# A change to a kernel

A Trainium2 kernel in raw Bass. Each change is traced through the code before it is run; then its result is given, and at the end why.

## The inputs

From the reference program:

~~~python
kernel_name = 'mk_pixart_resid_d4_seqx_r8_5d45a4'
~~~

The reference program's inputs, by name, type and shape:

~~~text
x: float32 [4, 512, 128]
cond_1024: float32 [4, 128]
ctx_1024: float32 [4, 77, 128]
mask_BxS_bf0: bool [4, 512]
mask_BxS2_bf0: bool [4, 77]
L0_xcond_q_mu: float32 [1, 1, 128]
L0_xcond_q_logsig: float32 [1, 1, 128]
L0_xcond_lnkv_g: float32 [128]
L0_xcond_lnkv_b: float32 [128]
L0_xcond_lnq_g: float32 [128]
L0_xcond_lnq_b: float32 [128]
L0_xcond_lnm_g: float32 [128]
L0_xcond_lnm_b: float32 [128]
L0_xcond_lnp_g: float32 [128]
L0_xcond_lnp_b: float32 [128]
L0_xcond_wk: float32 [128, 128]
L0_xcond_bk: float32 [128]
L0_xcond_wv: float32 [128, 128]
L0_xcond_bv: float32 [128]
L0_xcond_wq: float32 [128, 128]
L0_xcond_bq: float32 [128]
L0_xcond_wu: float32 [128, 128]
L0_xcond_bu: float32 [128]
L0_xcond_w1: float32 [128, 128]
L0_xcond_b1: float32 [128]
L0_xcond_w2: float32 [128, 128]
L0_xcond_b2: float32 [128]
L0_ffn_uzman_embeddings: float32 [8, 128]
L0_ffn_W1: float32 [8, 128, 512]
L0_ffn_b1: float32 [8, 512]
L0_ffn_W2: float32 [8, 512, 128]
L0_ffn_b2: float32 [8, 128]
L0_ffn_onbellek_durumu: float32 [8]
L1_xcond_ln1_w: float32 [128]
L1_xcond_ln1_b: float32 [128]
L1_xcond_ln2_w: float32 [128]
L1_xcond_ln2_b: float32 [128]
L1_xcond_Wq: float32 [1024, 128]
L1_xcond_Wkv: float32 [2048, 128]
L1_xcond_Wo: float32 [128, 1024]
L1_ffn_W1: float32 [8, 128, 512]
L1_ffn_W2: float32 [8, 512, 128]
L1_ffn_Wg: float32 [128, 8]
L1_ffn_bg: float32 [8]
L2_xcond_attn1_wq: float32 [128, 1024]
L2_xcond_attn1_wk: float32 [128, 1024]
L2_xcond_attn1_wv: float32 [128, 1024]
L2_xcond_attn1_wo: float32 [1024, 128]
L2_xcond_attn1_bo: float32 [128]
L2_xcond_attn2_wq: float32 [128, 1024]
L2_xcond_attn2_wk: float32 [128, 1024]
L2_xcond_attn2_wv: float32 [128, 1024]
L2_xcond_attn2_wo: float32 [1024, 128]
L2_xcond_attn2_bo: float32 [128]
L2_xcond_ff_w1: float32 [128, 1024]
L2_xcond_ff_b1: float32 [1024]
L2_xcond_ff_w2: float32 [512, 128]
L2_xcond_ff_b2: float32 [128]
L2_xcond_norm1_w: float32 [128, 256]
L2_xcond_norm1_b: float32 [256]
L2_xcond_norm2_w: float32 [128, 256]
L2_xcond_norm2_b: float32 [256]
L2_xcond_norm3_w: float32 [128, 256]
L2_xcond_norm3_b: float32 [256]
L2_ffn_gate_w: float32 [16, 128]
L2_ffn_gate_b: float32 [16]
L2_ffn_We1: float32 [16, 128, 64]
L2_ffn_be1: float32 [16, 64]
L2_ffn_We2: float32 [16, 64, 128]
L2_ffn_be2: float32 [16, 128]
L2_ffn_We3: float32 [16, 128, 64]
L2_ffn_be3: float32 [16, 64]
L2_ffn_ws1: float32 [128, 128]
L2_ffn_bs1: float32 [128]
L2_ffn_ws2: float32 [128, 128]
L2_ffn_bs2: float32 [128]
L2_ffn_ws3: float32 [128, 128]
L2_ffn_bs3: float32 [128]
L3_xcond_n1_w: float32 [6, 256, 128]
L3_xcond_n1_b: float32 [6, 256]
L3_xcond_n2_w: float32 [6, 256, 128]
L3_xcond_n2_b: float32 [6, 256]
L3_xcond_n3_w: float32 [6, 256, 128]
L3_xcond_n3_b: float32 [6, 256]
L3_xcond_qkv_w: float32 [6, 384, 128]
L3_xcond_so_w: float32 [6, 128, 128]
L3_xcond_cq_w: float32 [6, 128, 128]
L3_xcond_ck_w: float32 [6, 128, 128]
L3_xcond_cv_w: float32 [6, 128, 128]
L3_xcond_co_w: float32 [6, 128, 128]
L3_xcond_f1_w: float32 [6, 512, 128]
L3_xcond_f1_b: float32 [6, 512]
L3_xcond_f2_w: float32 [6, 128, 512]
L3_xcond_f2_b: float32 [6, 128]
L3_ffn_w_router: float32 [128]
L3_ffn_W1: float32 [128, 512]
L3_ffn_b1: float32 [512]
L3_ffn_W2: float32 [512, 128]
L3_ffn_b2: float32 [128]
~~~

## The kernel

This version passes the check below. Parts that the changes do not touch are left out, as marked.

~~~python
import numpy as np
from contextlib import ExitStack
import concourse.bass as bass
from concourse import mybir
from concourse.alu_op_type import AluOpType as ALU
F32 = mybir.dt.float32
BF = mybir.dt.bfloat16
I32 = mybir.dt.int32
U32 = mybir.dt.uint32
U8 = mybir.dt.uint8
ACT = mybir.ActivationFunctionType
AX = mybir.AxisListType.X
NB, NCTX, NL = 4, 77, 6
# ... lines 14 to 38 left out
    def __call__(self, key=None, free=()):
# ... lines 40 to 50 left out
    def at(self, key):
        return self.value(self.tab.get(key, 0))
# ... lines 53 to 55 left out
    def wait_ge(self, sem, value):
        if value > self.seen.get(sem.name, 0):
            self.e.wait_ge(sem, value)
            self.seen[sem.name] = value
class Use:
    known = False
    def __init__(self, ap, before=(), t=0.0, parts=None):
        self.ap, self.before, self.freed, self.t, self.parts = ap, before, [], t, parts
    def clear(self):
        r = []
        for u in self.before:
            if u.before:
                assert u.freed or not Use.known, "a buffer is taken whose use does not end"
                r += [s.value(n) for s, n in u.freed]
        return r
class Bufs:
    def __init__(self, aps):
        self.free = [Use(a) for a in aps]
    def ready(self, n):
        return sorted(u.t for u in self.free)[n - 1] if len(self.free) >= n else None
    def take(self):
        prev = min(self.free, key=lambda u: u.t)
        self.free.remove(prev)
        return Use(prev.ap, prev.parts or [prev])
    def give(self, u, t=0.0):
        u.t = t
        self.free.append(u)
# ... lines 83 to 86 left out
        u.parts = last
# ... lines 88 to 99 left out
        free = [k for k in range(len(self.aps)) if not self.held[k]]
# ... lines 101 to 104 left out
        u.at = (k,)
# ... lines 106 to 118 left out
        return min((t for t, _ in self.times()), default=None)
# ... lines 120 to 122 left out
        u.at = (k, k + 1)
# ... lines 124 to 137 left out
        u.at = (k,)
# ... lines 139 to 142 left out
class Want:
    def __init__(self, chain, bufs=(), after=0.0, bulk=False):
        self.chain, self.bufs, self.after, self.bulk = chain, bufs, after, bulk
        self.kind = "".join(step[0] for step in chain) + ("b" if bulk else "")
# ... lines 147 to 154 left out
        self.bias = o["bias"]
# ... lines 156 to 164 left out
    def emit(self, *step):
        self.order.append(step)
    def spawn(self, gen, owner=None):
        self.live.append([gen, None, None, owner])
# ... lines 169 to 235 left out
class Count:
    def then_inc(self, *a):
        return self
# ... lines 239 to 243 left out
    def value_load(self, *a, **k):
        return 0
def build(nc, d, out):
    ctx = ExitStack()
    with ctx:
        def sb(name, shape, dt=F32):
            return ctx.enter_context(nc.sbuf_tensor(name, shape, dt))[tuple(slice(None) for _ in shape)]
        T, A, V, G = (Sem(nc, ctx, n) for n in ("pe", "act", "dve", "pool"))
        chan = {}
        def D(name):
            if name not in chan:
                chan[name] = Sem(nc, ctx, name, 16)
            return chan[name]
# ... lines 257 to 263 left out
        RT = sb("RT", [128, 16])
# ... lines 265 to 267 left out
        EQS = sb("EQS", [128, 128])
        EN = sb("EN", [8, 132])
        ONB = sb("ONB", [128, 8])
# ... lines 271 to 273 left out
        wA = sb("wA", [128, WA_COLS])
        wB = sb("wB", [128, WB_COLS])
# ... lines 276 to 283 left out
        def view(area, cols):
            r, o = {}, 0
            for name, width in cols:
# ... lines 287 to 296 stand in the diff
            pass
# ... lines 298 to 301 left out
        slots = [[nc.dram_tensor(f"{n}{i}", (2944, 128), F32, kind="Internal").ap() for n in ("zslots", "yslots")] for i in range(2)]
# ... lines 303 to 323 left out
            c.ar = sb(n + "ar", [128, ARENA])
# ... lines 325 to 359 left out
        for c in cos:
            a, o = c.ar, [9712]
            def small(n, o=o, a=a):
                o[0] += n
# ... lines 364 to 378 stand in the diff
                r.over, r.upto = (wide[:, 64 * k:64 * k + 64].rearrange("p (a b) -> p a b", a=8) for k in range(2))
                r.past = wide[:, 0:8 * nk].rearrange("p (k e) -> p k e", k=nk)
                r.own, r.ids = own_[:, 0:nk], ids[:, 0:nk].bitcast(I32)
                r.blocks, r.ends, r.base = (share[:, 8 * k:8 * k + 8] for k in range(3))
                r.rank = rank.rearrange("p (t e) -> p t e", t=8)
# ... lines 384 to 390 stand in the diff
        for c in cos:
            e, o = Co(), [2300]
            def cut(n, o=o, a=c.ar):
# ... lines 394 to 398 left out
            e.y, e.z, e.zT, e.ring = cut4(512, 4), Bufs([cut4(512, 4)]), Bufs([cut(512)]), Bufs([cut(512)])
            e.st, e.mv, e.ve, e.rs, e.sm = cut4(24, 4), cut4(8, 4), cut(4), cut(4), cut4(768, 12)
# ... lines 401 to 406 stand in the diff
        cx = Co()
        cx.st, cx.mv = (cos[0].ar[:, o:o + 4 * k].rearrange("p (t d) -> p t d", t=4) for o, k in ((10000, 6), (10024, 2)))
        cx.ve, cx.rs = cos[0].ar[:, 10032:10036], cos[0].ar[:, 10036:10040]
# ... lines 410 to 433 left out
        for e in six:
            f, o = Co(), [4960 * (e.i // 2)]
            def own(n, o=o, a=cos[e.i % 2].ar):
# ... lines 437 to 472 left out
        def j4(ap, j, n=128):
            return ap[:, n * j:n * j + n]
        def bc4(ap):
            return ap.unsqueeze(1).to_broadcast([128, 4, ap.shape[1]])
# ... lines 477 to 484 left out
        ids = [0]
# ... lines 486 to 488 left out
        plan = Plan()
        emit, order = plan.emit, plan.order
# ... lines 491 to 519 left out
        first = {}
# ... lines 521 to 532 left out
        def stage0(c, b):
# ... lines 534 to 548 left out
            plan.spawn(values(), c)
            z, t = yield from ln_z(c, xb(b), 5.7, "A")
            while "eqs" not in first:
# ... lines 552 to 557 stand in the diff
                yield from do("s0base", c, ("base", k), w["bu"], chain=[("G", 1.3)], after=t)
                while b not in first:
# ... lines 560 to 629 left out
        def ahead(gates, rest, c):
# ... lines 631 to 637 left out
            plan.spawn(second(), c)
            yield from rest(c, c.i, *g)
# ... lines 640 to 646 stand in the diff
                fence("0")
                emit("load", "w2", "wB", "0")
                plan.stage("1")
# ... lines 650 to 654 left out
        def opening(c):
            yield from stage0(c, c.i)
            through(c.i)
            if c.i < 2:
                while "en" not in first:
# ... lines 660 to 666 stand in the diff
        def chain(c):
            for name, run in (("1", lambda: routed(c, "1")), ("2", lambda: both(stage2, c)),
# ... lines 669 to 678 left out
                if name not in begun:
                    begun[name] = c
# ... lines 681 to 694 stand in the diff
                        plan.spawn(init6())
                    elif name == "5":
                        emit("lay0", 1, "5")
        def attn64(c, w, q, qkey, segs, yb, tz, AO):
# ... lines 699 to 703 left out
            nk, nc_ = o, len(chunks)
# ... lines 705 to 817 left out
            for m in range(len(items) + lag):
# ... lines 819 to 832 left out
                if m >= lag:
                    g, i = items[m - lag]
                    P, tp = hold.pop(m - lag)
# ... lines 836 to 865 left out
        def routed(c, name):
            r, n = c.route[name], uid()
            nk, nb = r.nk, (r.nk + 3) // 4
            got, slots, loaded, have = [], [], {}, {}
# ... lines 870 to 899 left out
            def shares(k, q, b, m, t):
                t = yield from do("s1h", q, m, r, n, k, chain=[("V", 1.4)], after=t)
                (u, h), t = yield Want([("T", .6), ("A", .6)], [banks, c.ring], t)
# ... lines 903 to 909 stand in the diff
            plan.spawn(gates(1, c.alt, 2 + c.i), c)
# ... lines 911 to 913 left out
            (u,), t = yield Want([("T", .6), ("V", 3.0 + .6 * r.top)], [banks], max(got))
            emit("rank", r, n, u)
            banks.give(u, t[1])
# ... lines 917 to 925 stand in the diff
                    for m in range(r.top):
# ... lines 927 to 944 left out
            def store(h, m, y, t):
# ... lines 946 to 948 left out
            for i in range(nk + 1):
                if i < nk:
# ... lines 951 to 953 left out
                    wb, zt = loaded[i][0], have[i // 4][0]
# ... lines 955 to 961 left out
                if i >= 1:
                    k = i - 1
                    h, wb, th = hs.pop(k)
                    end = k % 4 == 3 or k == nk - 1
# ... lines 966 to 989 left out
        def stage4(c, b):
# ... lines 991 to 997 left out
            c.zT.give(zt, t)
            s, sh = ada(1, b)
            zt, key, tz = yield from ln_T(c, y, c.zT, t, s, sh)
# ... lines 1001 to 1007 stand in the diff
                begun["4b"] = c
                emit("gate", ("w_w4b", "w4b"))
# ... lines 1010 to 1072 left out
        def ln6(c, t, scale, bias, by="G"):
# ... lines 1074 to 1313 left out
        plan.merge([stage6(c) for c in six] + [context6()], six)
        fence("6")
        def sync(e):
            w = Waits(e)
# ... lines 1318 to 1325 stand in the diff
                e.dma_start(CST, d["cst"]).then_inc(*D("ld_c")("c"))
                e.dma_start(wB[:, 0:d["w0"].shape[1]], d["w0"]).then_inc(*D("w_w0")("w0"))
                e.dma_start(MU8, d["mk"]).then_inc(*D("ld_m")("m"))
                e.dma_start(MROW, d["mrow"]).then_inc(*D("ld_r")("r"))
                e.dma_start(CTXT, d["ctxT"]).then_inc(*D("ld_t")("t"))
# ... lines 1331 to 1352 stand in the diff
                    w.wait_ge(*s)
                e.dma_start(x.ap[:, 0:m, :], r.ZD[512 * h:512 * h + 128 * m, :].rearrange("(k p) d -> p k d", p=128)
                            ).then_inc(*D(f"zl{r.i}_{h % 2}")(("zl", n, h)))
# ... lines 1356 to 1362 stand in the diff
                e.dma_start(lay_at[l], d["lay"][l]).then_inc(*D(f"w_l{l}")(("lay", l)))
            def lay(l, ms):
                for m in ms:
                    w.wait_ge(*T.at(("fx2", m)))
                    w.wait_ge(*G.at(("yb", m)))
                e.dma_start(lay_at[l % 2], d["lay"][l]).then_inc(*D(f"w_l{l}")(("lay", l)))
            def lay7(ms):
                for m in ms:
                    w.wait_ge(*T.at(("fx2", m)))
                    w.wait_ge(*G.at(("yb", m)))
                e.dma_start(wB[:, 0:d["w7"].shape[1]], d["w7"]).then_inc(*D("w_w7")("w7"))
            def i6m():
                w.wait_ge(*D("st_m").at("m"))
                w.wait_ge(*V.at(("i64", 0)))
                for q in (T, A, V, G):
                    w.wait_ge(*q.at(("f", "4")))
                def fill(dst, rows, n):
                    e.dma_start(dst, ON2[rows, 0:n].unsqueeze(1).to_broadcast([rows.stop - rows.start, 32, n])
                                ).then_inc(*D("mk6")("mk"))
# ... lines 1382 to 1384 left out
                for b in range(4):
                    Q = six[b].QS.rearrange("p s (t q) -> p (s t) q", t=4)
                    K = six[b].KS.rearrange("p s (t q) -> p (s t) q", t=4)
                    for p in (0, 64):
                        fill(Q[p + 54:p + 55], slice(0, 1), 128)
                        e.dma_start(six[b].KS[p + 54:p + 55, :, :], MSCR[b:b + 1, 0:512].unsqueeze(1).to_broadcast([1, 8, 512])
                                    ).then_inc(*D("mk6")("mk"))
# ... lines 1392 to 1402 left out
            def rd(ch, n, a, ncol, S, runs, sfree, R):
# ... lines 1404 to 1409 left out
            def md(c, n0, h):
# ... lines 1411 to 1414 left out
            def mw(c, n0):
# ... lines 1416 to 1419 left out
            def rq(c, n0, g):
                w.wait_ge(*A.at(("rs", n0, g)))
                e.dma_start(c.Q16, c.R[0][0:97:32, :]).then_inc(*D(f"rq{c.i}")(("rq", n0, g)))
            def rw(c, n0, g):
                w.wait_ge(*V.at(("rv", n0, g)))
                e.dma_start(c.RD, c.Q16).then_inc(*D(f"rw{c.i}")(("rw", n0, g)))
            def rb(c, n0, g):
                w.wait_ge(*D(f"rw{c.i}").at(("rw", n0, g)))
                for p in range(2):
                    for h in range(2):
                        e.dma_start(c.R[p][64 - 64 * h:128 - 64 * h, :], c.RD[2 * p + h:2 * p + h + 1, :].to_broadcast([64, 512])
                                    ).then_inc(*D(f"rb{c.i}_{p}")(("rb", n0, g + p)))
            def store(b):
# ... lines 1433 to 1442 stand in the diff
                T.mark(("f", f))
# ... lines 1444 to 1446 left out
            def pre():
# ... lines 1448 to 1522 left out
            def gate_mm(c, n, zt, key, u, rhs, nr):
                w.wait_ge(*A.at(key))
                for s in u.clear():
                    w.wait_ge(*s)
                for j in range(4):
                    i = e.matmul(u.ap[:, nr * j:nr * j + nr], j4(zt.ap, j), rhs, start=True, stop=True)
                i.then_inc(*T(("gt", n)))
            def s1g(c, m, zt, key, u, r, n, k):
                w.wait_ge(*V.at("rt"))
# ... lines 1532 to 1538 stand in the diff
                    w.wait_ge(*V.at(("C", n, k)))
# ... lines 1540 to 1542 left out
                for k in range(1, 8):
                    e.matmul(u.ap[:, 8 * k:64], W1["ones"].bitcast(BF), r.CB[:, 0:64 - 8 * k], start=False, stop=k == 7, skip_group_check=True)
                for k in range(8):
# ... lines 1546 to 1551 stand in the diff
                for j in range(m):
# ... lines 1553 to 1574 stand in the diff
                C = smv(c, 5, 4, 8)
# ... lines 1576 to 1579 left out
                    i = e.transpose(j4(u.ap, j)[0:nr, :], C[:, j, :], IDN)
# ... lines 1581 to 1586 stand in the diff
                    i = e.matmul(j4(u.ap, j), j4(h.ap, j)[0:nr, :], rows, start=True, stop=True)
                i.then_inc(*T(("br2", n), free=[h]))
            def ex1(n, zt, z, key, w1, f, b1, u, h):
# ... lines 1590 to 1592 left out
                e.matmul(u.ap, w1, z, start=True, stop=True).then_inc(*T(("ex1", n), free=[zt] if zt else []))
# ... lines 1594 to 1902 left out
            def s7r(c, n, key, zt, u, prev):
# ... lines 1904 to 1906 left out
                e.matmul(u.ap, W7["wr"], zt.ap, start=True, stop=True).then_inc(*T(("s7r", n)))
            run(dict(gate=gate, fence=fence, pre=pre, cx2=cx2, ada=ada_, lnt=lnt, s0a=s0a, s0b=s0b, s0c=s0c, s0s=s0s, s0u=s0u,
                     s0w1=s0w1, s0w2=s0w2, en=en, s1g=s1g, s3g=s3g, s5g=s5g, br1=br1, br2=br2, ex1=ex1, ex2=ex2,
                     rank=rank, zbt=zbt, re1=re1, re2=re2, s2z=s2z, endz=endz, pq=pq, pk=pk, pv=pv, mx=mx, mxc=mxc, mt=mt, sc=sc, av=av, dv=dv, wo=wo, ff1=ff1,
                     ff2=ff2, s5t=s5t, s5e=s5e, s5f=s5f, s5o=s5o, lnt6=lnt6, rp=rp, v8=v8, vc=vc, m8=m8, m8c=m8c,
                     m8t=m8t, m8w=m8w, s8=s8, a8=a8, o8=o8, t8=t8, wo8=wo8, fx1=fx1, fx2=fx2, s7r=s7r, bar=bar))
        def scalar(e):
# ... lines 1914 to 1920 stand in the diff
            def bar(f):
# ... lines 1922 to 1926 left out
            def pre2():
                w.wait_ge(*D("w_w0").at("w0"))
                e.activation(EQS, W0["qls"], ACT.Exp).then_inc(*A("eqs"))
# ... lines 1930 to 1968 left out
            def re1(r, n, k, zt, wb, u, h, end):
                w.wait_ge(*T.at(("re1", n, k)))
                for s in h.clear():
                    w.wait_ge(*s)
                if r.name == "3":
# ... lines 1974 to 1980 stand in the diff
# ... lines 1981 to 1984 left out
                else:
                    e.activation(h.ap, u.ap, f, bias=b1).then_inc(*A(("h", n), free=[u]))
# ... lines 1987 to 2021 left out
            def ff1(c, m, i, zt, z, key, u, u2, hp, h):
# ... lines 2023 to 2025 left out
            def s5g(c, n, zt, key, u):
                lg = smv(c, 1, 4, 16)
# ... lines 2028 to 2034 left out
            def s5e(c, n, i, zt, key, ct, us, h):
                b1 = W5["be1"][:, i:i + 1] if i < 8 else W5["bs1"]
# ... lines 2037 to 2096 left out
        def vector(e):
            w = Waits(e)
            xs, rcs, mss = {}, {}, {}
            def gate(k):
# ... lines 2101 to 2106 left out
            def pre():
# ... lines 2108 to 2137 left out
            def s0a(c, b, n, u):
# ... lines 2139 to 2143 left out
                e.tensor_scalar(c.ar[:, 80:80 + NCTX], u.ap[:, 0:NCTX], W0["bk"], None, ALU.add).then_inc(*V())
                e.tensor_scalar(c.ar[:, 160:160 + NCTX], u.ap[:, 128:128 + NCTX], W0["bv"], None, ALU.add
                                ).then_inc(*V(("s0kv", n), free=[u]))
            def s0b(c, n, u):
                w.wait_ge(*T.at(("s0b", n)))
                e.tensor_copy(c.ar[:, 240:240 + NCTX], u.ap[:, 0:NCTX]).then_inc(*V())
# ... lines 2150 to 2157 left out
                                ).then_inc(*V(("s0vw", n), free=[u]))
# ... lines 2159 to 2165 stand in the diff
                w.wait_ge(*A.at(("z", z.n)))
                e.tensor_tensor(c.y, z.ap, bc4(W0["lpg"]), ALU.mult).then_inc(*V(free=[z]))
                w.wait_ge(*V.now())
                e.tensor_tensor(c.y, c.y, bc4(W0["lpb"]), ALU.add).then_inc(*V())
# ... lines 2170 to 2197 left out
            def s0w2(c, k, h, u):
                w.wait_ge(*T.at(("s0w2", k)))
                w.wait_ge(*G.at(("base2", k)))
                e.tensor_tensor(c.y, v4(u.ap), v4(c.ar[:, 1700:2212]), ALU.add).then_inc(*V(free=[u]))
# ... lines 2202 to 2212 left out
            def ada1():
# ... lines 2214 to 2220 stand in the diff
                w.wait_ge(*G.at("enp"))
                e.tensor_scalar(EN[:, 130:131], EN[:, 129:130], 1e-8, None, ALU.add).then_inc(*V())
                w.wait_ge(*V.now())
# ... lines 2224 to 2231 stand in the diff
                g, n = v.shape[1], v.shape[2]
# ... lines 2233 to 2269 left out
            def s1h(c, m, r, n, k):
# ... lines 2271 to 2273 left out
                w1, w2 = (r.wt[q][:, 4 * k:4 * k + 4] for q in range(2))
# ... lines 2275 to 2284 left out
            def br2(c, b, n, u, h, rows, nr):
# ... lines 2286 to 2289 left out
            def ex2(c, b, n, h, w2, acc, k, e_, C):
# ... lines 2291 to 2295 left out
                if C == "s7":
                    B2, cf = v4(c.T[:, 2, :]), c.sm[:, 5, 0:4]
                    e.tensor_tensor(B2, v4(acc.ap), bc4(W7["b2"]), ALU.add).then_inc(*V(free=[acc]))
# ... lines 2299 to 2356 left out
            def rv(c, n0, g):
                w.wait_ge(*D(f"rq{c.i}").at(("rq", n0, g)))
                e.reciprocal(c.Q16, c.Q16).then_inc(*V(("rv", n0, g)))
            def dm(c, n0, g, ao):
                w.wait_ge(*D(f"rb{c.i}_{g % 2}").at(("rb", n0, g)))
                w.wait_ge(*A.at(("ev", n0, g)))
                e.tensor_tensor(ao, ao, c.R[g % 2], ALU.mult).then_inc(*V(("dm", n0, g)))
            def wo(c, n0, g, wo_, u, yb, ao):
                w.wait_ge(*T.at(("wo", n0, g // 2)))
                w.wait_ge(*V.now())
                e.tensor_tensor(yb, yb, v4(u.ap), ALU.add).then_inc(*V(free=[u]))
# ... lines 2368 to 2378 stand in the diff
                w.wait_ge(*T.at(("rank", n)))
                e.tensor_tensor(r.over, bcE(u.ap[:, 64:72], 8), each(W1["over"], 8), ALU.is_gt).then_inc(*V())
                w.wait_ge(*V.now())
                e.tensor_reduce(r.blocks, r.over, AX, ALU.add).then_inc(*V())
                tt(r.upto, W1["upto"].rearrange("p (a b) -> p a b", a=8), each(r.blocks, 8), ALU.mult)
                w.wait_ge(*V.now())
                e.tensor_reduce(r.ends, r.upto, AX, ALU.add).then_inc(*V())
                tt(r.base, r.ends, r.blocks, ALU.subtract)
                w.wait_ge(*V.now())
                e.tensor_tensor(r.past, bcE(W1["block"][:, 0:r.nk], 8), each(r.ends, r.nk), ALU.is_ge).then_inc(*V())
                e.tensor_scalar(r.base, r.base, 128.0, None, ALU.mult).then_inc(*V())
                w.wait_ge(*V.now())
                e.tensor_reduce(r.own, r.past, AX, ALU.add).then_inc(*V())
                e.tensor_tensor(r.rank, u.ap[:, 0:64].rearrange("p (t n) -> p t n", t=8), each(r.base, 8), ALU.add).then_inc(*V(free=[u]))
                w.wait_ge(*V.now())
                e.tensor_scalar(r.ids, r.own, 7.0, None, ALU.min).then_inc(*V(("ids", n)))
                own = (r.over, r.upto)
# ... lines 2396 to 2403 left out
            def re2(r, n, k, h, wb, acc, y):
# ... lines 2405 to 2411 left out
            def ya(r, n, k):
# ... lines 2413 to 2424 left out
            def yb_(c, vec):
                w.wait_ge(*V.now())
                e.tensor_tensor(c.y, c.y, bc4(vec), ALU.add).then_inc(*V())
            def ff1(c, m, i, zt, z, key, u, u2, hp, h):
# ... lines 2429 to 2432 left out
                e.scalar_tensor_tensor(out=h, in0=u2.ap, scalar=W4F["b1"][:, i:i + 1], in1=c.T[:, i % 3, :],
                                       op0=ALU.add, op1=ALU.mult).then_inc(*V(("ffh", m, i), free=[u2]))
            def ff2(c, m, hs, hp, w2, u):
# ... lines 2436 to 2438 left out
            def sel():
                for q in (T, A, G):
                    w.wait_ge(*q.at(("f", "3")))
                e.tensor_copy(SEL.rearrange("p (e n) -> p e n", e=16), bcE(IDN[:, 0:16], 64)).then_inc(*V("sel"))
            def s5g(c, n, zt, key, u):
                lg, m1 = smv(c, 1, 4, 16), c.sm[:, 0, 0:4]
# ... lines 2445 to 2494 left out
                    e.tensor_tensor(h.ap, h.ap, us[2].ap, ALU.mult).then_inc(*V(("s5h", n, i), free=[us[2]]))
# ... lines 2496 to 2607 left out
                lnz(cx, "ctx", CT, CZ, None, NCTX)
# ... lines 2609 to 2615 stand in the diff
            w = Waits(e)
            def fence(f):
                G.mark(("f", f))
            def zs(r, n, j, m):
                w.wait_ge(*D("st_z").at("z"))
                w.wait_ge(*V.at(("pos", n)))
# ... lines 2622 to 2628 stand in the diff
            def bar(f):
                for s in (T, A, V, G):
                    w.wait_ge(*s.at(("f", f)))
            def pre():
# ... lines 2633 to 2674 left out
                e.tensor_tensor(S.ap, P0.ap if P0 else S.ap, P.ap, ALU.add).then_inc(*G(("S", n0, g), free=[P0, P] if P0 else [P]))
# ... lines 2676 to 2700 left out
                e.tensor_tensor(c.y, c.y, bc4(vec), ALU.add).then_inc(*G(("yb", m)))
            run(dict(zs=zs, yg=yg, fence=fence, pre=pre, ln=ln, cx0=cx0, pre2=pre2, lnb=lnb, s0base=s0base, en=en, s1g=s1g, sa=sa, bar=bar,
                     lng=lng, rp=rp, rps=rps, ybg=ybg))
        def run(steps):
            for name, *args in order:
                if name in steps:
                    steps[name](*args)
# ... lines 2708 to 2713 left out
        block = ctx.enter_context(nc.Block())
# ... lines 2715 to 2718 left out
        block.gpsimd(gpsimd)
CST_COLS = [("ident", 128), ("rope", 1024), ("condT", 4), ("first", 16), ("last", 8)]
# ... lines 2721 to 2728 stand in the diff
W5_COLS = [("gw", 16), ("gb", 16), ("We1", 1024), ("We3", 1024), ("We2", 1024), ("be1", 8), ("be3", 8),
           ("be2", 128), ("ws1", 128), ("ws3", 128), ("ws2", 128), ("bs1", 1), ("bs3", 1), ("bs2", 128)]
LAY_COLS = [(n, 256) for n in ("q", "k", "cq", "ck")] + [(n, 128) for n in ("v", "so", "cv", "co")] + \
# ... lines 2732 to 2738 stand in the diff
    return np.ascontiguousarray(np.broadcast_to(np.asarray(v).reshape(1, -1), (n, np.asarray(v).size)))
def _col(v):
    return np.asarray(v).reshape(-1, 128).T
def _pad(a):
    r = np.zeros((128, a.shape[1]), a.dtype)
    r[:a.shape[0]] = a
    return r
# ... lines 2746 to 2750 left out
def _pack(cols, parts):
    out = []
    for name, n in cols:
        a = np.asarray(parts[name])
        a = a.reshape(a.shape[0], -1)
        assert a.shape == (128, n), (name, a.shape, n)
        out.append(a)
    return np.ascontiguousarray(np.concatenate(out, axis=1))
def arrays_of(I):
# ... lines 2760 to 2777 left out
                                "first": _tile(np.arange(16, 0, -1, dtype=f)),
# ... lines 2779 to 2789 left out
    r["w0"] = _pack(W0_COLS, {
# ... lines 2791 to 2795 left out
        "lmb": _col(g("lnm_b")), "b1": _col(g("b1"))})
# ... lines 2797 to 2805 stand in the diff
                              "l2w": _col(g("ln2_w")), "l2b": _col(g("ln2_b"))})
    g = lambda n: I["L1_ffn_" + n]
# ... lines 2808 to 2817 stand in the diff
    r["w4a"] = _pack(W4A_COLS, at(1))
    r["w4b"] = _pack(W4A_COLS, at(2))
    r["w4f"] = _pack(W4F_COLS, {"w1": g("ff_w1"), "w2": _rows(g("ff_w2")), "b1": _col(g("ff_b1")), "b2": _tile(g("ff_b2"))})
# ... lines 2821 to 2845 left out
        "W2": _rows(g("W2")), "b2": _tile(g("b2")), "iota": _tile(np.arange(512, dtype=f)),
# ... lines 2847 to 2862 left out
~~~

## The check

Each version is built for the chip and then run in the instruction-level simulator with its race detector on. The run must end, and the outputs must be finite and agree with the reference within bounds. A version can fail by a data race, a semaphore race, a deadlock, NaN or inf, wrong values, a read of memory that it has not written, or a refusal by the build. The simulator fills memory that was never written with NaN and refuses most reads of bytes that still belong to an earlier tile. The race detector takes semaphore waits and drains, with what follows from them, as order. Queue order serves between TensorE's matmuls and transposes, except in the row-tile case below; on another engine it does not order a compute instruction's write after an earlier compute instruction's read, whatever the distance. It also counts as data races, when nothing orders them, two engines on one PSUM bank and 32-partition quadrant, reads included; two matmuls from different row tiles of one tiling mode into one bank and quadrant; and two Pool instructions in which different Q7 cores both read or both write the same 16 partitions, the cores being counted from each operand's start partition. A wait on an engine's compute instruction covers its earlier compute instructions. Most reads of SBUF or PSUM bytes last written under another tensor's name are refused, padding included.

## Change 1, to the kernel above

~~~diff
--- before.py
+++ after.py
@@ -287,10 +287,12 @@
                 r[name] = area[:, o:o + width]
                 o += width
             return r
-        W0, W1, W2 = view(wB, W0_COLS), view(wA[:, 7980:], W1_COLS), view(wB, W2_COLS)
-        W4A, W4B, W5, W7 = view(wA, W4A_COLS), view(wB, W4A_COLS), view(wA, W5_COLS), view(wB, W7_COLS)
+        W0, W1, W2 = view(wB, W0_COLS), view(wA[:, 8224:], W1_COLS), view(wB, W2_COLS)
+        W4A, W4B, W5, W7 = view(wB, W4A_COLS), view(wA, W4A_COLS), view(wB, W5_COLS), view(wA, W7_COLS)
+        W3 = view(wA[:, 8192:], W3_COLS)
+        WX = {"1": wA[:, 0:8224].rearrange("p (e n) -> p e n", e=8), "3": wA[:, 0:8192].rearrange("p (e n) -> p e n", e=8)}
         W4F = view(wA[:, 4224:], W4F_COLS)
-        lay_at = [wB[:, 0:LCOLS], wA[:, 0:LCOLS]]
+        lay_at = [wA[:, 0:LCOLS], wB[:, 0:LCOLS]]
         WL = [view(a, LAY_COLS) for a in lay_at]
         SEL = wA[:, 7200:8224]
         class Co:
@@ -364,15 +366,15 @@
                 return a[:, o[0] - n:o[0]]
             one, own_, slot, place, share = (small(n) for n in (128, 24, 16, 16, 32))
             ids, cb, wide, rank = small(24), small(32), small(184), small(64)
-            for name, top, nk, fourth in (("1", 2, 23, wA[:, 5896 + 1028 * c.i:6924 + 1028 * c.i]), ("3", 1, 15, a[:, 7432:8460])):
+            for name, top, nk in (("1", 2, 23), ("3", 1, 15)):
                 r = Co()
                 c.route[name] = r
                 r.i, r.name, r.top, r.nk = c.i, name, top, nk
                 r.Z = a[:, 0:1024].rearrange("p (t d) -> p t d", t=8)
                 r.G = [r.Z, a[:, 1024:2048].rearrange("p (t d) -> p t d", t=8)]
                 r.B = Bufs([a[:, o:o + 512].rearrange("p (k d) -> p k d", k=4) for o in (1024, 1536)])
-                r.wring = [a[:, o:o + 1028] for o in (2560, 5376, 6404)] + [fourth]
-                r.W, r.zT = Bufs(r.wring), Bufs([c.T[:, 0, :], c.T[:, 1, :]])
+                r.all, r.W = WX[name], Bufs([a[:, o:o + 516] for o in (2560, 5376, 6404, 7432)])
+                r.zT = Bufs([c.T[:, 0, :], c.T[:, 1, :]])
                 r.Y = Bufs([areas[c.i][:, 0:512], areas[c.i][:, 512:1024]])
                 r.O = [one[:, 64 * k:64 * k + 64].rearrange("p (t e) -> p t e", t=8) for k in range(2)]
                 r.CB = cb.bitcast(BF)
@@ -384,7 +386,7 @@
                 r.slot = [slot[:, 8 * k:8 * k + 8] for k in range(2)]
                 r.pos = [place[:, 8 * k:8 * k + 8].bitcast(U32) for k in range(2)]
                 r.wt = [c.sm[:, 8 + k, 0:8] for k in range(2)]
-                r.pack, r.wide = {"1": "x1", "3": "x3"}[name], {"1": 1028, "3": 1024}[name]
+                r.w2 = {"1": 516, "3": 512}[name]
                 r.f, r.table = {"1": (ACT.Gelu, "gelu"), "3": (ACT.Gelu_apprx_tanh, "tanh")}[name]
                 r.ZD, r.YD = c.ZD, c.YD
         four = list(cos)
@@ -401,6 +403,8 @@
             e.ar = cut(2300)
             four.append(e)
         c0 = cos[0]
+        W1E = view(c0.ar[:, 9200:], W1E_COLS)
+        B2 = EQS[0:8, :]
         MROW = c0.T[0:4, 2, 0:160].bitcast(U8)[:, 0:NKM]
         MROWB = c0.T[0:4, 2, 160:480].bitcast(BF)[:, 0:NKM]
         MSCR = nc.dram_tensor("mscr", (4, NKM), BF, kind="Internal").ap()
@@ -552,6 +556,9 @@
                 yield
             t = yield from do("s0d", c, z, chain=[("V", 1.4)], after=max(t, first["eqs"]))
             c.z.give(z, t)
+            first["noise"] = first.get("noise", 0) + 1
+            if first["noise"] == 4:
+                emit("w1b")
             for it in range(3):
                 k = uid()
                 zt, key, tz = yield from ln_T(c, c.y, c.zT, t, None, None, "A")
@@ -640,7 +647,7 @@
             while not got:
                 yield
             yield from rest(q, 2 + c.i, *got[0])
-        begun, done, quarter, zero, issued = {}, {}, [], set(), {"w1", "w2", "w4a", "w4f"}
+        begun, done, quarter, zero, issued = {}, {}, [], set(), {"x1", "w2"}
         def through(what):
             zero.add(what)
             if len(zero) == 5:
@@ -660,7 +667,7 @@
                     yield
                 c.work = ORDER["0"]["stagger"] + ORDER["1"]["apart"] * c.i
                 yield from chain(c)
-        PACK = {"1": "w1", "2": "w2", "3": "w1", "4": "w4a", "5": "w5"}
+        PACK = {"1": "x1", "2": "w2", "3": "x3", "4": "w4a", "5": "w5"}
         def loads(pack, area, f):
             yield from do("load", pack, area, f, chain=[("S", .4)], after=max(plan.clock[k] for k in "TAVG"))
             issued.add(pack)
@@ -681,14 +688,21 @@
                     if name != "1":
                         plan.stage(name)
                     emit("gate", ("w_" + PACK[name], PACK[name]))
+                    if name in "13":
+                        emit("gate", (f"w_w{name}", f"w{name}"))
                 c.work += ORDER[name].get("shift", 0.0) * c.i
                 yield from run()
                 done.setdefault(name, []).append(c)
                 if len(done[name]) == 2:
                     fence(name)
-                    if name == "2":
-                        plan.spawn(loads("w4b", "wB", "2"))
+                    if name == "1":
+                        emit("load", "w3", "w3", "1")
+                        plan.spawn(loads("x3", "x3", "1"))
+                    elif name == "2":
+                        plan.spawn(loads("w4a", "wB", "2"))
                     elif name == "3":
+                        plan.spawn(loads("w4b", "wA", "3"))
+                        plan.spawn(loads("w4f", "wF", "3"))
                         emit("sel")
                     elif name == "4":
                         emit("lay0", 0, "4")
@@ -903,7 +917,7 @@
                 emit("br1", q, m, u, h, 8)
                 banks.give(u, t[1])
                 (u,), t = yield Want([("T", .95), ("V", .69)], [banks], t[1])
-                emit("br2", q, b, m, u, h, W1["b2"][0:8, :], 8)
+                emit("br2", q, b, m, u, h, B2, 8)
                 banks.give(u, t[1])
                 c.ring.give(h, t[0])
                 ends.append(t[1])
@@ -917,9 +931,9 @@
             tp = t[1]
             def weights():
                 for k in range(nk):
-                    (wb,), t = yield Want([("S", .8)], [r.W], tp)
-                    emit("wl", r, n, k, wb)
-                    loaded[k] = wb, t[0] + 2.0
+                    (wb,), t = yield Want([("V", .65)], [r.W], tp)
+                    emit("wc", r, n, k, wb)
+                    loaded[k] = wb, t[0]
             def scatter():
                 t = tp
                 for j in range(8):
@@ -1001,7 +1015,7 @@
             quarter.append(c)
             if len(quarter) == 4:
                 emit("fence", "4a")
-                plan.spawn(loads("w5", "wA", "4a"))
+                plan.spawn(loads("w5", "wB", "4a"))
             while "w4b" not in issued or "w4f" not in issued:
                 yield
             if "4b" not in begun:
@@ -1318,8 +1332,14 @@
             def load(pack, area, f):
                 for s in (T, A, V, G):
                     w.wait_ge(*s.at(("f", f)))
-                o = {"wA": wA, "wB": wB, "wC": wA[:, 7168:], "wF": wA[:, 4224:]}[area]
+                if pack == "x3":
+                    e.dma_start(WX["3"], d["x3"].rearrange("e p n -> p e n")).then_inc(*D("w_x3")("x3"))
+                    return
+                o = {"wA": wA, "wB": wB, "wF": wA[:, 4224:], "w3": wA[:, 8192:]}[area]
                 e.dma_start(o[:, 0:d[pack].shape[1]], d[pack]).then_inc(*D("w_" + pack)(pack))
+            def w1b():
+                w.wait_ge(*V.at("noise"))
+                e.dma_start(B2, d["w1b"]).then_inc(*D("w_w1b")("w1b"))
             def pre():
                 e.dma_start(CT, d["ctx"]).then_inc(*D("ld_ctx")("ctx"))
                 e.dma_start(X, d["x"]).then_inc(*D("ld_x")("x"))
@@ -1331,22 +1351,14 @@
                 for lo, hi, a in AW:
                     e.dma_start(a, d["ada"][:, 128 * lo:128 * hi]).then_inc(*D("w_ada")("ada"))
                 e.dma_start(AB, d["ada"][:, 42 * 128:42 * 129]).then_inc(*D("w_ada")("ada"))
-                e.dma_start(wA[:, 7980:7980 + d["w1"].shape[1]], d["w1"]).then_inc(*D("w_w1")("w1"))
-                e.dma_start(wA[:, 0:4224], d["w4a"]).then_inc(*D("w_w4a")("w4a"))
-                e.dma_start(wA[:, 4224:5896], d["w4f"]).then_inc(*D("w_w4f")("w4f"))
+                e.dma_start(wA[:, 8224:8224 + d["w1"].shape[1]], d["w1"]).then_inc(*D("w_w1")("w1"))
+                e.dma_start(c0.ar[:, 9200:9200 + d["w1e"].shape[1]], d["w1e"]).then_inc(*D("w_w1")("w1"))
+                e.dma_start(WX["1"], d["x1"].rearrange("e p n -> p e n")).then_inc(*D("w_x1")("x1"))
                 w.wait_ge(*V.at("mrowb"))
                 e.dma_start(MSCR, MROWB).then_inc(*D("st_m")("m"))
                 for c in cos:
                     e.dma_start(c.ZD.rearrange("(k p) d -> k p d", p=128), d["none"].unsqueeze(0).to_broadcast([23, 128, 128])
                                 ).then_inc(*D("st_z")("z"))
-            def wl(r, n, k, wb):
-                w.wait_ge(*V.at(("ids", n)))
-                for s in wb.clear():
-                    w.wait_ge(*s)
-                x = e.value_load(r.ids[0:1, k:k + 1], min_val=0, max_val=7)
-                j = next(j for j, a in enumerate(r.wring) if a is wb.ap)
-                e.dma_start(wb.ap[:, 0:r.wide], d[r.pack][bass.ds(x, 1), :, :].rearrange("o p n -> (o p) n")
-                            ).then_inc(*D(f"wl{r.i}_{j}")(("wl", n, k)))
             def zl(r, n, h, m, x):
                 w.wait_ge(*D(f"zs{r.i}").at(("zs", n)))
                 for s in x.clear():
@@ -1356,7 +1368,7 @@
             def ysd(r, n, h, m, y):
                 w.wait_ge(*V.at(("ye", n, h)))
                 e.dma_start(r.YD[512 * h:512 * h + 128 * m, :].rearrange("(k p) d -> p k d", p=128),
-                            y.ap[:, 0:128 * m].rearrange("p (k d) -> p k d", k=m)).then_inc(*D(f"ys{r.i}")(("ys", n), free=[y]))
+                            y.ap[:, 0:128 * m].rearrange("p (k d) -> p k d", k=m)).then_inc(*D(f"ys{r.i}_{h % 2}")(("ys", n), free=[y]))
             def lay0(l, f):
                 for s in (T, A, V, G):
                     w.wait_ge(*s.at(("f", f)))
@@ -1433,10 +1445,11 @@
                 w.wait_ge(*V.at(("x7", b)))
                 o = out.rearrange("b (t p) e -> p b t e", p=128)
                 e.dma_start(o[:, b], xb(b)).then_inc(*D("st_o")("o"))
-            run(dict(load=load, pre=pre, wl=wl, zl=zl, ysd=ysd, lay0=lay0, lay=lay, lay7=lay7, i6m=i6m, rd=rd, md=md, mw=mw, rq=rq, rw=rw, rb=rb, out=store))
+            run(dict(load=load, pre=pre, zl=zl, w1b=w1b, ysd=ysd, lay0=lay0, lay=lay, lay7=lay7, i6m=i6m, rd=rd, md=md, mw=mw, rq=rq, rw=rw, rb=rb, out=store))
             w.wait_ge(*D("st_o").at("o"))
         def tensor(e):
             w = Waits(e)
+            own = {}
             def gate(k):
                 w.wait_ge(*D(k[0]).at(k[1]))
             def fence(f):
@@ -1532,7 +1545,7 @@
                 gate_mm(c, m, zt, key, u, RT, 16)
                 zt.freed.append((T, T.n))
             def s3g(c, m, zt, key, u, r, n, k):
-                gate_mm(c, m, zt, key, u, W1["wg"], 8)
+                gate_mm(c, m, zt, key, u, W3["wg"], 8)
                 zt.freed.append((T, T.n))
             def rank(r, n, u):
                 for k in range(2):
@@ -1546,6 +1559,9 @@
                     i = e.matmul(u.ap[:, 64:72], W1["ones"].bitcast(BF), r.CB[:, 8 * k:8 * k + 8], start=k == 0, stop=k == 7)
                 i.then_inc(*T(("rank", n)))
             def zbt(r, n, h, m, x, u, zt):
+                w.wait_ge(*V.at(("ids", n)))
+                for j in range(m):
+                    own[n, 4 * h + j] = e.value_load(r.ids[0:1, 4 * h + j:4 * h + j + 1], min_val=0, max_val=7)
                 w.wait_ge(*D(f"zl{r.i}_{h % 2}").at(("zl", n, h)))
                 for s in u.clear():
                     w.wait_ge(*s)
@@ -1553,22 +1569,22 @@
                     i = e.transpose(j4(u.ap, j), x.ap[:, j, :], IDN)
                 i.then_inc(*T(("zbt", n, h), free=[x]))
             def re1(r, n, k, zt, wb, u, h, end):
-                j = next(j for j, a in enumerate(r.wring) if a is wb.ap)
                 w.wait_ge(*A.at(("zb", n, k // 4)))
-                w.wait_ge(*D(f"wl{r.i}_{j}").at(("wl", n, k)))
+                w.wait_ge(*V.at(("wc", n, k)))
                 for s in u.clear():
                     w.wait_ge(*s)
                 for j in range(4):
                     i = e.matmul(j4(u.ap, j), j4(wb.ap, j), j4(zt.ap, k % 4), start=True, stop=True)
-                i.then_inc(*T(("re1", n, k), free=[zt] if end else []))
+                i.then_inc(*T(("re1", n, k), free=[zt, wb] if end else [wb]))
             def re2(r, n, k, h, wb, acc, y):
                 w.wait_ge(*A.at(("re1", n, k)))
                 if k % 4 == 0:
                     for s in acc.clear():
                         w.wait_ge(*s)
                 for j in range(4):
-                    i = e.matmul(j4(acc.ap, k % 4), j4(h.ap, j), j4(wb.ap, 4 + j), start=j == 0, stop=j == 3)
-                i.then_inc(*T(("re2", n, k), free=[h, wb]))
+                    w2 = r.all[:, bass.ds(own[n, k], 1), r.w2 + 128 * j:r.w2 + 128 * j + 128].rearrange("p e n -> p (e n)")
+                    i = e.matmul(j4(acc.ap, k % 4), j4(h.ap, j), w2, start=j == 0, stop=j == 3)
+                i.then_inc(*T(("re2", n, k), free=[h]))
             def s5g(c, n, zt, key, u):
                 gate_mm(c, n, zt, key, u, W5["gw"], 16)
             def br1(c, n, u, h, nr):
@@ -1581,6 +1597,7 @@
                 i.then_inc(*T(("br1", n)))
             def br2(c, b, n, u, h, rows, nr):
                 w.wait_ge(*A.at(("br1", n)))
+                w.wait_ge(*D("w_w1b").at("w1b"))
                 for s in u.clear():
                     w.wait_ge(*s)
                 for j in range(4):
@@ -1914,7 +1931,7 @@
             w = Waits(e)
             def gate(k):
                 w.wait_ge(*D(k[0]).at(k[1]))
-                if k[0] != "w_w1":
+                if k[0] not in ("w_x1", "w_w1"):
                     w.wait_ge(*V.at("ada"))
             def fence(f):
                 A.mark(("f", f))
@@ -1974,7 +1991,7 @@
                     e.activation(h.ap, u.ap, r.f).then_inc(*A(("re1", n, k), free=[u]))
                     return
                 for j in range(4):
-                    i = e.activation(j4(h.ap, j), j4(u.ap, j), r.f, bias=wb.ap[:, 1024 + j:1025 + j])
+                    i = e.activation(j4(h.ap, j), j4(u.ap, j), r.f, bias=wb.ap[:, 512 + j:513 + j])
                 i.then_inc(*A(("re1", n, k), free=[u, wb]))
             def ex1(n, zt, z, key, w1, f, b1, u, h):
                 w.wait_ge(*T.at(("ex1", n)))
@@ -2159,7 +2176,7 @@
             def s0d(c, z):
                 w.wait_ge(*A.at(("z", z.n)))
                 w.wait_ge(*A.at("eqs"))
-                e.tensor_tensor(c.y, z.ap, bc4(EQS), ALU.mult).then_inc(*V(free=[z]))
+                e.tensor_tensor(c.y, z.ap, bc4(EQS), ALU.mult).then_inc(*V("noise", free=[z]))
                 w.wait_ge(*V.now())
                 e.tensor_tensor(c.y, c.y, bc4(W0["qmu"]), ALU.add).then_inc(*V())
             def s0p(c, z):
@@ -2214,7 +2231,7 @@
                 w.wait_ge(*V.now())
                 e.tensor_scalar(ADA[:, 0:21, :], ADA[:, 0:21, :], 1.0, None, ALU.add).then_inc(*V("ada"))
             def en(u):
-                E = W1["E"][0:8, :]
+                E = W1E["E"][0:8, :]
                 w.wait_ge(*D("w_w1").at("w1"))
                 e.scalar_tensor_tensor(out=EN[:, 0:128], in0=E, scalar=1.0, in1=E, op0=ALU.mult, op1=ALU.mult,
                                        accum_out=EN[:, 128:129]).then_inc(*V("en0"))
@@ -2224,8 +2241,8 @@
                 e.reciprocal(EN[:, 131:132], EN[:, 130:131]).then_inc(*V())
                 w.wait_ge(*V.now())
                 e.tensor_scalar(EN[:, 0:128], E, EN[:, 131:132], None, ALU.mult).then_inc(*V("en"))
-                e.tensor_scalar(ONB, W1["onb"], 0.1, None, ALU.mult).then_inc(*V())
-                e.tensor_copy(RT[:, 0:8], W1["ET"]).then_inc(*V())
+                e.tensor_scalar(ONB, W1E["onb"], 0.1, None, ALU.mult).then_inc(*V())
+                e.tensor_copy(RT[:, 0:8], W1E["ET"]).then_inc(*V())
                 w.wait_ge(*T.at("en"))
                 e.tensor_copy(RT[:, 8:16], u.ap[:, 0:8]).then_inc(*V("rt", free=[u]))
             def first_max(v, oh, mx_, m2, prio):
@@ -2368,11 +2385,17 @@
             def s3g(c, m, zt, key, u, r, n, k):
                 lg, C = smv(c, 2, 4, 8), r.O[0][:, 4 * k:4 * k + 4, :]
                 w.wait_ge(*T.at(("gt", m)))
-                e.tensor_tensor(lg, u.ap[:, 0:32].rearrange("p (t n) -> p t n", t=4), bc4(W1["bg"]), ALU.add
+                e.tensor_tensor(lg, u.ap[:, 0:32].rearrange("p (t n) -> p t n", t=4), bc4(W3["bg"]), ALU.add
                                 ).then_inc(*V(free=[u]))
                 first_max(lg, C, c.sm[:, 0, 24:28], c.sm[:, 0, 28:32], cc["first"][:, 8:16])
                 w.wait_ge(*V.now())
                 e.tensor_copy(r.CB[:, 32 * k:32 * k + 32].rearrange("p (t n) -> p t n", t=4), C).then_inc(*V(("C", n, k)))
+            def wc(r, n, k, wb):
+                w.wait_ge(*V.at(("ids", n)))
+                for s in wb.clear():
+                    w.wait_ge(*s)
+                x = e.value_load(r.ids[0:1, k:k + 1], min_val=0, max_val=7)
+                e.tensor_copy(wb.ap[:, 0:r.w2], r.all[:, bass.ds(x, 1), 0:r.w2].rearrange("p e n -> p (e n)")).then_inc(*V(("wc", n, k)))
             def rank(r, n, u):
                 def each(v, k):
                     return v.unsqueeze(1).to_broadcast([128, k, v.shape[1]])
@@ -2609,7 +2632,7 @@
             run(dict(gate=gate, fence=fence, bar=bar, pre=pre, pre3=pre3, pre4=pre4, cx0=cx0, cx1=cx1, ln=ln, lnz=lnz, s0a=s0a,
                      s0b=s0b, s0c=s0c, s0d=s0d, s0p=s0p, s0s=s0s, s0u=s0u, s0w2=s0w2, xadd=xadd, ada=ada_, ada1=ada1,
                      en=en, s1g=s1g, s1h=s1h, br2=br2, ex2=ex2, i64=i64, s2z=s2z, mx=mx, mxc=mxc, ms=ms, rv=rv, dm=dm,
-                     wo=wo, s3g=s3g, rank=rank, re2=re2, ya=ya, yb=yb_, ff1=ff1, ff2=ff2, sel=sel, s5g=s5g, s5h=s5h, s5e=s5e, s5o=s5o, mk6=mk6,
+                     wo=wo, s3g=s3g, wc=wc, rank=rank, re2=re2, ya=ya, yb=yb_, ff1=ff1, ff2=ff2, sel=sel, s5g=s5g, s5h=s5h, s5e=s5e, s5o=s5o, mk6=mk6,
                      rp=rp, m8=m8, m8c=m8c, m8t=m8t, m8w=m8w, o8=o8, wo8=wo8, fx2=fx2,
                      s7r=s7r, s7c=s7c, s7w=s7w))
         def gpsimd(e):
@@ -2622,7 +2645,8 @@
                 e.indirect_dma_start(out=r.ZD, out_offset=bass.IndirectOffsetOnAxis(ap=r.pos[m][:, j:j + 1], axis=0), in_=r.Z[:, j, :],
                                      in_offset=None).then_inc(*D(f"zs{r.i}")(("zs", n)))
             def yg(r, n, j, m):
-                w.wait_ge(*D(f"ys{r.i}").at(("ys", n)))
+                for q in range(2):
+                    w.wait_ge(*D(f"ys{r.i}_{q}").at(("ys", n)))
                 e.indirect_dma_start(out=r.G[m][:, j, :], out_offset=None, in_=r.YD,
                                      in_offset=bass.IndirectOffsetOnAxis(ap=r.pos[m][:, j:j + 1], axis=0)
                                      ).then_inc(*D(f"yg{r.i}_{j // 4}")(("yg", n, j // 4)))
@@ -2721,8 +2745,9 @@
 ADA_COLS = [("w", 42 * 128), ("b", 42)]
 W0_COLS = [(n, 128) for n in ("wk", "wv", "wqT", "wu", "w1", "w2", "bu", "b2", "lpg", "lpb", "qmu", "qls")] + \
     [("cond", 512)] + [(n, 1) for n in ("kvg", "kvb", "bk", "bv", "lqg", "lqb", "bq", "lmg", "lmb", "b1")]
-W1_COLS = [("ET", 8), ("E", 128), ("b2", 128), ("onb", 8), ("wg", 8), ("bg", 8), ("over", 8), ("upto", 64), ("block", 23),
-           ("before", 64), ("ones", 64)]
+W1_COLS = [("over", 8), ("upto", 64), ("block", 23), ("before", 64), ("ones", 64)]
+W1E_COLS = [("ET", 8), ("E", 128), ("onb", 8)]
+W3_COLS = [("wg", 8), ("bg", 8)]
 W2_COLS = [("wq", 1024), ("wk", 1024), ("wv", 1024), ("wo", 1024), ("l1w", 1), ("l1b", 1), ("l2w", 1), ("l2b", 1)]
 W4A_COLS = [("wq", 1024), ("wk", 1024), ("wv", 1024), ("wo", 1024), ("bo", 128)]
 W4F_COLS = [("w1", 1024), ("w2", 512), ("b1", 8), ("b2", 128)]
@@ -2732,7 +2757,7 @@
     [("f1", 512), ("f2", 512), ("f1b", 4), ("f2b", 128)]
 W7_COLS = [("wr", 128), ("W1", 512), ("b1", 4), ("W2", 512), ("b2", 128), ("iota", 512), ("idx", 4)]
 LCOLS = sum(n for _, n in LAY_COLS)
-WA_COLS = 7980 + sum(n for _, n in W1_COLS)
+WA_COLS = 8224 + sum(n for _, n in W1_COLS)
 WB_COLS = max(sum(n for _, n in c) for c in (W0_COLS, W2_COLS, W4A_COLS, W5_COLS))
 ARENA = 10900
 def _tile(v, n=128):
@@ -2797,9 +2822,10 @@
     exp1 = lambda w: w.transpose(1, 0, 2).reshape(128, -1)
     g = lambda n: I["L0_ffn_" + n]
     E = g("uzman_embeddings")
-    parts = {"ET": E.T, "E": _pad(E), "b2": _pad(g("b2")), "onb": _tile(g("onbellek_durumu"))}
+    r["w1e"] = _pack(W1E_COLS, {"ET": E.T, "E": _pad(E), "onb": _tile(g("onbellek_durumu"))})
+    r["w1b"] = np.ascontiguousarray(g("b2"))
     inner = lambda w: w.reshape(8, 4, 128, 128).transpose(0, 2, 1, 3).reshape(8, 128, 512)
-    r["x1"] = np.ascontiguousarray(np.concatenate([g("W1"), inner(g("W2")), g("b1").reshape(8, 4, 128).transpose(0, 2, 1)], axis=2))
+    r["x1"] = np.ascontiguousarray(np.concatenate([g("W1"), g("b1").reshape(8, 4, 128).transpose(0, 2, 1), inner(g("W2"))], axis=2))
     g = lambda n: I["L1_xcond_" + n]
     r["w2"] = _pack(W2_COLS, {"wq": g("Wq").T, "wk": g("Wkv")[:1024].T, "wv": g("Wkv")[1024:].T,
                               "wo": _crossed(g("Wo").T), "l1w": _col(g("ln1_w")), "l1b": _col(g("ln1_b")),
@@ -2808,10 +2834,10 @@
     r["x3"] = np.ascontiguousarray(np.concatenate([g("W1"), inner(g("W2"))], axis=2))
     r["none"] = np.zeros((128, 128), f)
     halves = lambda a: np.ascontiguousarray((a.astype(f).view(np.uint32) >> 16).astype(np.uint16)).view(f)
-    parts.update({"wg": g("Wg"), "bg": _tile(g("bg")), "over": _tile(128.0 * np.arange(8, dtype=f)),
+    r["w3"] = _pack(W3_COLS, {"wg": g("Wg"), "bg": _tile(g("bg"))})
+    r["w1"] = _pack(W1_COLS, {"over": _tile(128.0 * np.arange(8, dtype=f)),
                   "upto": _tile(np.tril(np.ones((8, 8), f))), "block": _tile(np.arange(23, dtype=f)),
                   "before": halves(np.triu(np.ones((128, 128), f), 1)), "ones": halves(np.ones((128, 128), f))})
-    r["w1"] = _pack(W1_COLS, parts)
     g = lambda n: I["L2_xcond_" + n]
     at = lambda k: {"wq": g(f"attn{k}_wq"), "wk": g(f"attn{k}_wk"), "wv": g(f"attn{k}_wv"),
                     "wo": _crossed(g(f"attn{k}_wo")), "bo": _tile(g(f"attn{k}_bo"))}
~~~

### Trace

1. Hunks in order.
- Views: W1 moves to `wA[:, 8224:]`; W4A and W5 move to wB; W4B and W7 move to wA; W3 and WX are new; `lay_at` becomes [wA, wB].
- Routes: weight slots shrink to 516 columns, and `r.all` is the resident pack.
- W1E is at `c0.ar[:, 9200:]`; B2 reuses `EQS[0:8, :]`; `w1b` is emitted at the fourth noise step.
- `issued`, `PACK`, gates and loads are re-planned for the new areas.
- `br2` takes B2; `weights` emits `wc` on Vector instead of `wl` on sync.
- sync: `load` gains x3, `w1b` is added, `pre` loads w1, w1e and x1, `wl` goes, and `ysd` uses two semaphores by parity.
- tensor: `zbt` loads expert ids into `own`; `re1` waits on `wc`; `re2` reads `r.all` dynamically.
- scalar, vector, gpsimd: gate, bias column, noise key, W1E and W3 names, `wc`, and two waits in `yg`.
- Host: column lists and packs are reordered.

2. Space in wA. W1 is 8+64+23+64+64 = 223 columns, so it spans 8224 to 8447, and `WA_COLS = 8224 + ...` agrees. x1 is 8 × 1028 = 8224 columns, and x3 is 8 × 1024 = 8192. W3 takes 8192 to 8208, which is the tail of x1, free after stage 1. Do the W3 or x3 loads overwrite x1 early? `load` waits for `("f", "1")` on T, A, V and G, so no.

3. Host layout. x1 is now W1 (512), b1 (4), inner W2 (512), so `r.w2` = 516 for "1" and the bias is at `wb.ap[:, 512 + j:513 + j]`. For "3" W2 starts at 512. `re2` reads from `r.w2 + 128 * j`; j = 3 ends at 516+512 = 1028, and at 1024 for "3". The three agree.

4. Weight ring. `wc` copies `r.w2` columns (516 for "1", 512 for "3") after `V.at(("ids", n))` and `wb.clear()`. In stage 1, `re1` on T lists `[zt, wb]` or `[wb]` as freed, and the activation lists `[u, wb]`, so both readers of the slot free it. In stage 3 the activation has no bias read, and T alone frees it. `re2` no longer reads `wb`, which is why it gives only `h`. Trips k = 0..3 take the four slots; k = 4 clears the earlier use. Closed.

5. `own`. `zbt` for h loads ids 4h to 4h+m-1, and `re2` for k uses `own[n, k]` with k // 4 = h. k = 0, k = 13 (h = 3) and k = 22 (h = 5, m = 3) are all loaded before use, because `re1` needs `zb`, which needs `zbt`. Tensor waits for `ids` first. How many registers these loads hold is not decided by the printed lines.

6. B2 in EQS. Could the DMA overwrite EQS before the last `s0d` read? `w1b` is emitted when `first["noise"] == 4`, and it waits on the `noise` key, marked by all four multiplies. With the table filled before the real pass, `at` gives the last mark, so all four reads precede the write. `br2` waits for `w_w1b`. Closed as far as printed.

7. `ysd` parity. Each of `ys{i}_0` and `ys{i}_1` gets several increments, and `yg` waits for the key on both. Both chunk parities exist with 6 and 4 chunks. Closed.

8. W1E. It takes 144 columns, 9200 to 9344, below `small`, which starts at 9712. `en` waits for `w_w1` at `w1`, whose last mark counts both DMAs. Whether the stage-0 cuts of the other two contexts reach 9200 depends on lines left out; the printed ones do not settle it.

9. Weights of stages 4 and 5. w4a goes to wB after fence "2", w4b to `wA[:, 0:4224]` and w4f to `wA[:, 4224:5896]` after fence "3"; SEL sits at 7200. w5 goes to wB after fence "4a". W4A, W4B and W5 views match those areas. `lay0(0, "4")` now writes wA and `lay0(1, "5")` writes wB, each after its former tenant's fence.

10. Stage 6 and 7. NL = 6, and `lay` writes `lay_at[l % 2]`. Now layers 0, 2, 4 are in wA and layers 1, 3, 5 in wB. Before, layer 4 was in wB and layer 5 in wA, so W7 in wB took over layer 4's area. W7 is now `view(wA, W7_COLS)`. Does its load follow? The diff holds no hunk over `lay7`, which stays `e.dma_start(wB[:, 0:d["w7"].shape[1]], d["w7"])`. W7 is 128+512+4+512+128+512+4 = 1800 columns, so `wB[:, 0:1800]` is overwritten, which includes layer 5's q, k, cq, ck, v and so weights, while the W7 views read wA.

11. Consequences. `lay7` waits only for `T.at(("fx2", m))` and `G.at(("yb", m))` of its `ms`. Its emit is left out; its place as the successor of the area that held layer 4 means the `ms` of layer 4. Then nothing orders the w7 write after layer 5's matmul reads of wB, nor after the layer-5 DMA into wB: the Trainium skill states that two DMAs, even on one queue, are not ordered without a semaphore wait. That is a data race. If `ms` were layer 5's, there would be no race, but `s7r` would still use `W7["wr"]` from wA, which holds layer 4's q columns: finite and wrong. Those bytes were written under the same tensor name, so no unwritten read arises.

12. Weighing. The reshuffled routing closes in the printed lines. The unmoved `lay7` destination cannot be correct: an unordered w7 write over live layer-5 weights is met first, in stage 6, and wrong values would follow in stage 7. The forecast is a data race on wB, with wrong values as the alternative if the hidden emit places the load later.

Verdict before the run: it fails with a data race (chance of passing: 3 in 100).

### Result

The version failed with a data race.

~~~text
RaceCondition: Single-core race (core 0)
READ(wB) without proper synchronization with prior op WRITE(wB) that updates s_w_w70 to 16, but this READ only waited on s_w_w70 >= 0. The prior op is SDMA packets on HWDGE queue of SP (qSPDynamicHW) engines 0,1,2,3,4,5,6,7,8,9,10,11,12,13,14,15 (#1021 on engine 0).
Prior Instruction I-1592 :  SP DMACopy wait:S[s_pool0]>=1046 out=[dt.float32@wB_set:[[4224, 128], [1, 1800]]] in=[dt.float32@in_w7_set:[[1800, 128], [1, 1800]]] queue=qSPDynamicHW mode=Copy oob_is_err=True cce_op=AluOpType.bypass single_packet=False ant_dge_precooked=True  update:S[s_w_w70]+=16
Current Instruction I-22300 :  PE Matmult wait:S[s_dve0]>=3252 out=[dt.float32@ps1_set:[[1024, 128], [1, 512]]] in=[dt.float32@c1m_set+3264:[[6144, 128], [1, 512]], dt.float32@wB_set+512:[[4224, 128], [1, 128]]] start_tensor_calc=True stop_tensor_calc=True tile_size=(128, 128) tile_position=(0, 0) 
~~~

## Trying a fix

Steps 10 and 11 found it. The prior WRITE on wB, 1800 columns from `in_w7`, is `lay7`; the PE read I-22300 of wB at +512 waited only on `s_w_w70 >= 0`. The w7 destination must follow its view into wA, the area of layer 4.

~~~diff
--- before.py
+++ after.py
@@ -1383,5 +1383,5 @@
                     w.wait_ge(*T.at(("fx2", m)))
                     w.wait_ge(*G.at(("yb", m)))
-                e.dma_start(wB[:, 0:d["w7"].shape[1]], d["w7"]).then_inc(*D("w_w7")("w7"))
+                e.dma_start(wA[:, 0:d["w7"].shape[1]], d["w7"]).then_inc(*D("w_w7")("w7"))
             def i6m():
                 w.wait_ge(*D("st_m").at("m"))
~~~

The w7 load then fills the columns that the W7 views read, and leaves layer 5 in wB alone. Its waits on `fx2` and `yb` likely name the last uses of layer 4, which now sits in wA. The 1800 columns fit in wA and touch neither SEL nor W1. The run had already reached stage 6, so the remaining risk is a second fault in stage 7 or in the values of the new routing. Chance of passing: 93 in 100.

The patched version passed the check.

The pass confirms that the w7 load belongs in wA and that nothing the fault hid fails the check; the patched version was not run on a chip. The patch cures the fault: it moves one destination, adds no wait and gives up no part of the change. The forecast guessed at the left-out `ms`, likely layer 4's; the pass fits that but does not print it. The printed lines show no other place to mend.

## Why change 1 failed

A DMA write and an engine's read of the same bytes need semaphore waits or drains, or what follows from them, to order them. A load's waits protect only bytes whose earlier uses they cover, directly or through what follows from them. Before the change layer 4 lived in wB and layer 5 in wA, so the waits of `lay7` (likely on layer 4) covered its write. A chip would be harmed too, by the code alone: layer 5 weights can be overwritten, and the W7 views read layer 4's remains in wA (not run).

The trace in hindsight. Step 10 decided it: it followed the moved views to the one DMA whose destination stayed behind. Step 11 named the unordered write against layer 5's matmuls, and the message bears out that missing order. The second fault of step 11, `W7["wr"]` read from wA while w7 went to wB, is absent from the patched version. The message does not bear out that step's further claim, that the layer-5 DMA into wB was unordered too.

Steps 5, 6 and 8 left register counts, other EQS readers and context extents to unprinted lines; the patched version, which changed the destination alone, passed, and that settles these for the checker.

To carry over. When a change swaps which buffer each alternating layer uses, list every DMA destination beside every view of that buffer, including the loader of the pack that follows the last layers, and check whose last uses its waits cover.
